# Mixed-expert tail: router gates and shared-expert SiLU moved to ScalarE sigmoid, with the gate computation, second normalisation and router matmul rescheduled

A Trainium2 kernel in raw Bass, reviewed for correctness before it was run.

## The reference

~~~python
import numpy as np
import jax
import jax.numpy as jnp
def _softmax(x, axis=-1):
    return jax.nn.softmax(x, axis=axis)
def _gelu(x):
    return jax.nn.gelu(x, approximate=True)
def _silu(x):
    return jax.nn.silu(x)
def _sigmoid(x):
    return jax.nn.sigmoid(x)
def _layernorm(x, axis=-1, eps=1e-05):
    m = jnp.mean(x, axis=axis, keepdims=True)
    v = jnp.var(x, axis=axis, keepdims=True)
    return (x - m) / jnp.sqrt(v + eps)
def _scatter_add(tgt, idx, src, axis=0):
    return tgt.at[idx].add(src)
def _segment_sum(src, seg, n):
    return jax.ops.segment_sum(src, seg, n)
kernel_name = 'mk_seq_postln_d1_jaxref_r8_d2a7df'
def setup_inputs(seed: int=0):
    np.random.seed(seed)
    _w = jnp.asarray
    def _L0_attn_setup():
        import jax, jax.numpy as jnp
        import numpy as np
        B, N, DIM = (2, 256, 128)
        H = 16
        HD = DIM // H
        key = jax.random.key(seed)
        ks = jax.random.split(key, 4)
        x = jax.random.normal(ks[0], (B, N, DIM), dtype=jnp.float32)
        w_qkv = jax.random.normal(ks[1], (DIM, 3 * DIM), dtype=jnp.float32) / np.sqrt(DIM)
        w_proj = jax.random.normal(ks[2], (DIM, DIM), dtype=jnp.float32) / np.sqrt(DIM)
        b_proj = jax.random.normal(ks[3], (DIM,), dtype=jnp.float32) * 0.01
        return {'x': x, 'w_qkv': w_qkv, 'w_proj': w_proj, 'b_proj': b_proj}
    _L0_attn_in = _L0_attn_setup()
    def _L0_ffn_setup():
        import jax, jax.numpy as jnp
        import numpy as np
        D_MODEL = 128
        H_SHARED = 256
        H_ROUTED = 128
        N_EXPERTS = 8
        TOP_K = 2
        key = jax.random.key(seed)
        ks = jax.random.split(key, 8)
        B, T = (2, 256)
        sc_d = 1.0 / np.sqrt(D_MODEL)
        sc_hs = 1.0 / np.sqrt(H_SHARED)
        sc_hr = 1.0 / np.sqrt(H_ROUTED)
        return {'x': jax.random.normal(ks[0], (B, T, D_MODEL), dtype=jnp.float32), 'router_w': jax.random.normal(ks[1], (N_EXPERTS, D_MODEL), dtype=jnp.float32) * sc_d, 'router_bias': jnp.zeros((N_EXPERTS,), dtype=jnp.float32), 'sw1': jax.random.normal(ks[2], (D_MODEL, H_SHARED), dtype=jnp.float32) * sc_d, 'sw3': jax.random.normal(ks[3], (D_MODEL, H_SHARED), dtype=jnp.float32) * sc_d, 'sw2': jax.random.normal(ks[4], (H_SHARED, D_MODEL), dtype=jnp.float32) * sc_hs, 'ew1': jax.random.normal(ks[5], (N_EXPERTS, D_MODEL, H_ROUTED), dtype=jnp.float32) * sc_d, 'ew2': jax.random.normal(ks[6], (N_EXPERTS, H_ROUTED, D_MODEL), dtype=jnp.float32) * sc_hr}
    _L0_ffn_in = _L0_ffn_setup()
    _d = {'L0_attn_x': _L0_attn_in['x'], 'L0_attn_w_qkv': _L0_attn_in['w_qkv'], 'L0_attn_w_proj': _L0_attn_in['w_proj'], 'L0_attn_b_proj': _L0_attn_in['b_proj'], 'L0_ffn_router_w': _L0_ffn_in['router_w'], 'L0_ffn_router_bias': _L0_ffn_in['router_bias'], 'L0_ffn_sw1': _L0_ffn_in['sw1'], 'L0_ffn_sw3': _L0_ffn_in['sw3'], 'L0_ffn_sw2': _L0_ffn_in['sw2'], 'L0_ffn_ew1': _L0_ffn_in['ew1'], 'L0_ffn_ew2': _L0_ffn_in['ew2']}
    _x0 = _d['L0_attn_x']
    _d['L0_attn_x'] = jax.random.normal(jax.random.fold_in(jax.random.key(seed), 1), (8, 1024, 128), dtype=_x0.dtype)
    del _x0
    return _d
def reference(L0_attn_x, L0_attn_w_qkv, L0_attn_w_proj, L0_attn_b_proj, L0_ffn_router_w, L0_ffn_router_bias, L0_ffn_sw1, L0_ffn_sw3, L0_ffn_sw2, L0_ffn_ew1, L0_ffn_ew2):
    def _L0_attn_ref(x, w_qkv, w_proj, b_proj):
        import jax, jax.numpy as jnp
        import numpy as np
        B, N, DIM = (2, 256, 128)
        H = 16
        HD = DIM // H
        b, n, c = x.shape
        scale = HD ** (-0.5)
        qkv = jnp.einsum('bnc,cd->bnd', x, w_qkv)
        qkv = qkv.reshape(b, n, 3, H, HD).transpose(2, 0, 3, 1, 4)
        q, k, v = (qkv[0], qkv[1], qkv[2])
        q = q * scale
        attn = jnp.einsum('bhnd,bhmd->bhnm', q, k)
        attn = jax.nn.softmax(attn, axis=-1)
        out = jnp.einsum('bhnm,bhmd->bhnd', attn, v)
        out = out.transpose(0, 2, 1, 3).reshape(b, n, c)
        return jnp.einsum('bnc,cd->bnd', out, w_proj) + b_proj
    def _L0_ffn_ref(x, router_w, router_bias, sw1, sw3, sw2, ew1, ew2):
        import jax, jax.numpy as jnp
        import numpy as np
        D_MODEL = 128
        H_SHARED = 256
        H_ROUTED = 128
        N_EXPERTS = 8
        TOP_K = 2
        B, T, C = x.shape
        xf = x.reshape(-1, C)
        shared_out = jax.nn.silu(xf @ sw1) * (xf @ sw3) @ sw2
        s = jax.nn.sigmoid((xf @ router_w.T).astype(jnp.float32))
        sel_scores = s + router_bias.astype(jnp.float32)
        _, topk_idx = jax.lax.top_k(sel_scores, TOP_K)
        s_sel = jnp.take_along_axis(s, topk_idx, axis=1)
        denom = s_sel.sum(axis=1, keepdims=True)
        gates = jnp.where(denom > 1e-09, s_sel / (denom + 1e-09), 1.0 / TOP_K).astype(x.dtype)
        one_hot = jax.nn.one_hot(topk_idx, N_EXPERTS, dtype=x.dtype)
        comb = jnp.einsum('nke,nk->ne', one_hot, gates)
        h = jax.nn.gelu(jnp.einsum('nd,edh->neh', xf, ew1), approximate=False)
        y = jnp.einsum('neh,ehd->ned', h, ew2)
        routed_out = jnp.einsum('ned,ne->nd', y, comb)
        return (shared_out + routed_out).reshape(B, T, C)
    x = L0_attn_x
    x = _layernorm(x + _L0_attn_ref(x, L0_attn_w_qkv, L0_attn_w_proj, L0_attn_b_proj), axis=-1)
    x = _layernorm(x + _L0_ffn_ref(x, L0_ffn_router_w, L0_ffn_router_bias, L0_ffn_sw1, L0_ffn_sw3, L0_ffn_sw2, L0_ffn_ew1, L0_ffn_ew2), axis=-1)
    return x
_drawn_inputs = setup_inputs
def setup_inputs(seed=0):
    import zlib
    import numpy as np
    out = dict(_drawn_inputs(seed))
    spreads = {'L0_ffn_router_bias': (0.0, 0.1)}
    factors = {}
    for name, (base, spread) in spreads.items():
        noise = np.random.default_rng([zlib.crc32(name.encode()), seed]).standard_normal(out[name].shape)
        drawn = base * np.exp(spread * noise) if base else spread * noise
        out[name] = jnp.asarray(drawn.astype(out[name].dtype))
    for name, factor in factors.items():
        out[name] = (out[name] * factor).astype(out[name].dtype)
    return out
~~~

## The kernel before

This version passed the check below.

Parts that the change does not touch are left out, as marked.

~~~python
from contextlib import ExitStack
import concourse.bass as bass
from concourse import mybir
F32 = mybir.dt.float32
BF16 = mybir.dt.bfloat16
ALU = mybir.AluOpType
ACT = mybir.ActivationFunctionType
AX = mybir.AxisListType
P = 128
PARTS = 6
PAIRS_IN_FLIGHT = 3
EXP_SLOTS = 4
LN_EPS = 1e-5
SAFE = 30.0
def count(it, per, k):
    return it * per + k
def wait(eng, sem, value):
    if isinstance(value, int) and value <= 0:
        return
    eng.wait_ge(sem, value)
def rounds(eng, n, body):
    body(0, True, n == 1)
# ... lines 23 to 27 left out
class Chain:
    def __init__(self, eng, sem):
        self.eng, self.sem, self.per, self.lead, self.it, self.k = eng, sem, 0, 0, 0, 0
    def ahead(self):
        self.lead, self.k = self.k, 0
    def begin(self, it, first, missing=0):
        if not first and not self.per:
            self.per, self.lead = self.k + missing, self.lead - missing
        self.it, self.k = it, 0
    def step(self, ins):
        self.k += 1
        ins.then_inc(self.sem, 1)
        self.eng.wait_ge(self.sem, count(self.it, self.per, self.lead + self.k))
def seq_postln_moe_kernel(nc: bass.Bass, xT, x, w_qkv, w_proj, b_proj, router_wT, router_bias,
                          sw1, sw3, sw2, ew1, ew2, out):
    C, T = xT.shape
    N = 1024
    B = T // N
    HEADS = 16
    D = C // HEADS
    E = ew1.shape[0]
    HS = sw1.shape[1]
    SB = HS // P
    NT = N // P
    ROWS = D * PARTS + D
    SHIFT = D * PARTS
    GROUP = 4
    GROUPS = B * HEADS // GROUP
    NC = 512
    CH = N // NC
    scale = float(D) ** -0.5
    ITS = GROUPS // 2
    STEPS = 2 * CH * NT
    CHUNKS = T // NC
    CT = NC // P
    Q_PARTS = (0, 0, 1, 1, 0, 2)
    K_PARTS = (0, 1, 0, 1, 2, 0)
    q_rows = nc.dram_tensor("q_rows", [B * HEADS, ROWS, N], BF16, kind="Internal").ap()
    k_rows = nc.dram_tensor("k_rows", [B * HEADS, SHIFT, N], BF16, kind="Internal").ap()
    with ExitStack() as top:
        def sb(name, shape, dt=F32, ctx=top):
            return ctx.enter_context(nc.sbuf_tensor(name, shape, dt))
        def sem(name, ctx=top):
            return ctx.enter_context(nc.semaphore(name))
        psum = top.enter_context(nc.psum_tensor("psum", [P, 8, NC], F32))
# ... lines 73 to 90 left out
        with ExitStack() as ctx:
# ... lines 92 to 99 left out
            STORES = 2 * PARTS + 1
# ... lines 101 to 134 left out
            def _(sp):
                sp.dma_start(w_sb[:], w_qkv).then_inc(w_in, 16)
                def load_x(it, u):
                    wait(sp, v_mm, count(it, 2, u - 1))
                    sp.dma_start(x_sb[:, u], xT[:, bass.ds((it * 2 + u) * N, N)]).then_inc(x_in[u], 16)
                load_x(0, 0)
# ... lines 141 to 161 left out
            def _(pe):
                pe.wait_ge(w_in, 16)
                def body(it, first, last):
                    for u in range(2):
                        pe.wait_ge(x_in[u], count(it, 16, 16))
                        for s in range(2):
                            wait(pe, qk_out, count(it, 4, 2 * u + s - 1))
                            for c in range(CH):
                                mm = pe.matmul(qk_ps[:, s, c * NC:(c + 1) * NC], w_sb[:, s * C:(s + 1) * C],
                                               x_sb[:, u, c * NC:(c + 1) * NC], start=True, stop=True)
                            mm.then_inc(qk_mm, 1)
                        wait(pe, v_out, count(it, 2, u))
                        for t in range(NT):
                            mm = pe.matmul(v_ps[:, t], x_sb[:, u, t * P:(t + 1) * P], w_sb[:, 2 * C:3 * C],
# ... lines 176 to 182 left out
                def bound_sums(it, u):
                    pe.wait_ge(bound_out, count(it, 2, u + 1))
                    wait(pe, bound_max, count(it, 2, u))
                    for c in range(CH):
                        mm = pe.matmul(b_ps[0:HEADS, c * NC:(c + 1) * NC], head_of[:],
# ... lines 188 to 193 left out
            def _(act):
                def bounds(it, u):
                    v = u % 2
                    act.wait_ge(k_abs_out, count(it, 2, u + 1))
                    wait(act, stored[v], count(it + (u - v) // 2, STORES * 16, 0))
                    act.activation(bound[:, v], qk[:, v, 0], ACT.Abs, scale=k_abs[:, v:v + 1]).then_inc(bound_out, 1)
                def body(it, first, last):
                    for u in range(2):
                        for s in range(2):
                            act.wait_ge(qk_mm, count(it, 4, 2 * u + s + 1))
                            wait(act, bound_out, count(it, 2, u - 1))
                            act.activation(qk[:, u, s], qk_ps[:, s], ACT.Copy,
                                           scale=scale if s == 0 else 1.0).then_inc(qk_out, 1)
                            act.wait_ge(qk_out, count(it, 4, 2 * u + s + 1))
                            if not first:
# ... lines 209 to 213 left out
                        for r in range(2):
                            for h in range(2):
                                ins = act.activation(v_all[:, bass.ds(4 * it + 2 * u + r, 1), h].rearrange(
                                                         "p o t c -> p (o t) c"),
                                                     v_ps[:, :, (2 * r + h) * GROUP * D:(2 * r + h + 1) * GROUP * D],
                                                     ACT.Copy)
                        ins.then_inc(v_out, 1)
                rounds(act, B // 2, body)
                bounds(B // 2 - 1, 1)
            @block.vector
            def _(dve):
# ... lines 225 to 246 left out
                dve.wait_ge(bound_max, B)
                dve.tensor_reduce(b_all[:], b_max[:], AX.X, ALU.max).then_inc(b_step, 1)
                dve.wait_ge(b_step, 1)
                dve.tensor_scalar(above[:], b_all[:], SAFE, None, ALU.is_gt).then_inc(above_out, 1)
                dve.wait_ge(above_mm, 1)
                dve.tensor_copy(loose[:], b_ps[0:1, 0:1]).then_inc(loose_out, 1)
# ... lines 253 to 272 left out
        with ExitStack() as ctx:
# ... lines 274 to 284 left out
            TILES = GROUP * NT
# ... lines 286 to 289 left out
            def _(sp):
                def body(it, first, last):
                    for u in range(2):
                        wait(sp, s_mm, count(it, 2 * TILES, (u - 1) * TILES))
                        load_rows(sp, q_rows, SHIFT, q_sb, u, it, qk_in[u])
                        load_rows(sp, k_rows, SHIFT, k_sb, u, it, qk_in[u])
# ... lines 296 to 298 left out
            def _(pe):
                def body(it, first, last):
                    for u in range(2):
                        pe.wait_ge(qk_in[u], count(it, 64, 64))
                        for i in range(TILES):
                            j, t = divmod(i, NT)
                            pair, hh = divmod(j, 2)
                            rows = slice(64 * hh, 64 * hh + SHIFT)
                            wait(pe, s_max, count(it, 2 * TILES, u * TILES + i - 1))
                            for c in range(CH):
                                mm = pe.matmul(s_ps[:, i % 2, c * NC:(c + 1) * NC],
# ... lines 310 to 312 left out
                        pe.wait_ge(s_max, count(it, 2 * TILES, (u + 1) * TILES))
                        wait(pe, m_split, count(it, 2, u))
                        for t in range(NT):
                            mm = pe.transpose(t_ps[0:GROUP, t * P:(t + 1) * P], mx[:, u, t, :], ident[:])
# ... lines 317 to 320 left out
            def _(dve):
                chain = Chain(dve, m_step)
                def body(it, first, last):
                    chain.begin(it, first)
                    for u in range(2):
# ... lines 326 to 330 left out
                        dve.wait_ge(m_tr, count(it, 2, u + 1))
                        wait(dve, m_store, count(it, 32, 16 * u))
                        chain.step(dve.tensor_copy(shift[:, 0], t_ps[0:GROUP]))
                        chain.step(dve.tensor_tensor(mxT[:, 0], t_ps[0:GROUP], shift[:, 0], ALU.subtract))
# ... lines 335 to 351 left out
        with ExitStack() as ctx:
# ... lines 353 to 367 left out
            PAIRS = 2 * STEPS
            OCH = 2 * CH
# ... lines 370 to 374 left out
            def _(sp):
                def body(it, first, last):
                    for u in range(2):
                        wait(sp, scores, count(it, PAIRS, (u + 1) * PAIRS // 2 - PAIRS))
                        load_rows(sp, q_rows, ROWS, q_sb, u, it, rows_in[u])
                        load_rows(sp, k_rows, SHIFT, k_sb, u, it, rows_in[u])
# ... lines 381 to 388 left out
            def _(pool):
# ... lines 390 to 392 left out
                def body(it, first, last):
                    for u in range(2):
                        wait(pool, pv, count(it, STEPS, (u + 1) * STEPS // 2 - STEPS))
                        src = v_all[:, bass.ds(it, 1), u].rearrange("p o t (j d) -> p (o t) j d", j=GROUP)
                        pool.tensor_copy(v_w[:, u, :, :, 0:D], src).then_inc(v_ready, 1)
                rounds(pool, ITS, body)
            @block.tensor
            def _(pe):
                pe.wait_ge(v_zero, 2)
                def score_pair(it, p):
# ... lines 403 to 406 left out
                    if c == 0 and t == 0 and pair == 0:
                        pe.wait_ge(rows_in[u], count(it + nxt, 64, 64))
                    wait(pe, exps, count(it, PAIRS, last_user(p) + 1))
                    for hh in range(2):
                        rows = slice(64 * hh, 64 * hh + ROWS)
# ... lines 412 to 414 left out
                def weigh(it, s):
# ... lines 416 to 419 left out
                    if t == 0:
                        wait(pe, o_norm, count(it, OCH, o - 1))
                    pe.wait_ge(exps, count(it, PAIRS, 2 * s + 2))
                    for j in range(GROUP):
# ... lines 424 to 434 left out
                def body(it, first, last):
                    for s in range(STEPS):
# ... lines 437 to 439 left out
                        weigh(it, s)
                        if s % NT == 1 and not (first and s < NT):
                            turn(it, s // NT - 1)
                    if last:
# ... lines 444 to 446 left out
            def _(act):
                def body(it, first, last):
                    for p in range(PAIRS):
                        s, pair = divmod(p, 2)
                        act.wait_ge(scores, count(it, PAIRS, p + 1))
                        if pair == 0:
                            wait(act, pv, count(it, STEPS, s - EXP_SLOTS + 1))
                        act.activation(p_sb[:, s % EXP_SLOTS, 2 * pair:2 * pair + 2, :],
                                       psum[:, 2 * slot(p):2 * slot(p) + 2, :], ACT.Exp).then_inc(exps, 1)
                rounds(act, ITS, body)
            @block.vector
            def _(dve):
                def body(it, first, last):
                    for o in range(OCH):
                        dve.wait_ge(pv, count(it, STEPS, NT * (o + 1)))
                        dve.tensor_copy(o_sb[:, o % 2], psum[:, 6 + o % 2]).then_inc(o_out, 1)
                        dve.wait_ge(o_tr, count(it, OCH, o + 1))
                        turned = psum[:, 6 + o % 2, :].rearrange("p (t j r) -> p t j r", t=CT, j=GROUP)
                        dve.reciprocal(r_sb[:], turned[:, :, :, D]).then_inc(recip, 1)
                        dve.wait_ge(recip, count(it, OCH, o + 1))
                        dst = attn_all[:, bass.ds(it, 1), o // CH, o % CH].rearrange(
                            "p o t (j d) -> p (o t) j d", j=GROUP)
                        dve.tensor_tensor(dst, turned[:, :, :, 0:D],
                                          r_sb[:].unsqueeze(3).broadcast_to([P, CT, GROUP, D]),
                                          ALU.mult).then_inc(o_norm, 1)
                rounds(dve, ITS, body)
        mixed_tail(nc, psum, attn_all, ident, x, weights, weights_in, E, ew1.shape[2], SB, out)
def mixed_tail(nc, psum, attn_all, ident, x, weights, weights_in, E, H, SB, out):
    T, C = x.shape
    NC = 512
    CT = NC // P
    CHUNKS = T // NC
    CH = 2
    QUARTERS = attn_all.shape[1] * 2 * CH // CHUNKS
    UPS = 2 * SB + E
    DOWNS = 1 + E
    LAG = 2 * SB + 1
    H_BANKS = (2, 3, 4)
    Y_BANKS = (5, 6, 7)
    with ExitStack() as ctx:
        def sb(name, shape, dt=F32):
            return ctx.enter_context(nc.sbuf_tensor(name, shape, dt))
        def sem(name):
            return ctx.enter_context(nc.semaphore(name))
        before = sb("before", [P, E, E])
        x_t = sb("x_t", [P, 2, CT, C])
        a_t = sb("a_t", [P, 2, CT, C])
        aT = sb("aT", [C, NC])
        u1 = sb("u1", [P, CT, C])
        x1 = sb("x1", [P, 2, CT, C])
        x1T = sb("x1T", [C, 2, NC])
        st_2 = sb("st_2", [P, 2, CT, 6])
        mean_2 = sb("mean_2", [P, 2, CT])
        apart_2 = sb("apart_2", [P, 2, CT])
        ve_2 = sb("ve_2", [P, 2, CT])
        rstd_2 = sb("rstd_2", [P, 2, CT])
        neg_half = sb("neg_half", [P, CT])
        neg = sb("neg", [P, CT, E])
        euler = sb("euler", [P, CT, E])
        power_e = sb("power_e", [P, CT, E])
        sg = sb("sg", [P, CT, E])
        den_s = sb("den_s", [P, CT, E])
        sel = sb("sel", [P, CT, E])
        gt = sb("gt", [P, CT, E, E])
        eq = sb("eq", [P, CT, E, E])
        mask = sb("mask", [P, CT, E])
        sm = sb("sm", [P, CT, E])
        hm = sb("hm", [P, CT, E])
        den = sb("den", [P, CT])
        den1 = sb("den1", [P, CT])
        okd = sb("okd", [P, CT])
        rden = sb("rden", [P, CT])
        half = sb("half", [P, CT])
        comb = sb("comb", [P, 2, CT, E])
        tanh = sb("tanh", [P, 2, NC])
        silu = sb("silu", [P, 2, NC])
        gated = sb("gated", [P, SB, NC])
        act_h = sb("act_h", [H, 3, NC])
        acc = sb("acc", [P, 2, CT, C])
        o_t = sb("o_t", [P, 2, CT, C])
        consts = sem("consts")
        x_in = [sem(f"tx_in{i}") for i in range(2)]
        x_biased = sem("x_biased")
# ... lines 530 to 534 left out
        var_in = [sem(f"var_in{i}") for i in range(2)]
        std_out = [sem(f"std_out{i}") for i in range(2)]
        x1_ready = sem("x1_ready")
        x1_tr = sem("x1_tr")
        x1T_out = sem("x1T_out")
        logits = sem("logits")
        neg_out = sem("neg_out")
        power_out = sem("power_out")
        comb_out = sem("comb_out")
        up = sem("up")
        tanh_out = sem("tanh_out")
        silu_out = sem("silu_out")
        gated_out = sem("gated_out")
        gelu_out = sem("gelu_out")
        down = sem("down")
        added = sem("added")
        dve_step = sem("t_step")
# ... lines 552 to 554 left out
        WEIGHTS = len(weights)
        wp, rw, s1, s3, s2, e1, e2, pbias, rbias = weights
        block = ctx.enter_context(nc.Block())
        ROUNDS = CHUNKS // CH
        def banks(i):
            return psum[:, i].rearrange("p (t c) -> p t c", t=CT)
        @block.sync
        def _(sp):
            def load_x(it, u):
                wait(sp, u_ready, count(it, CH, u - 1))
                sp.dma_start(x_t[:, u], x[bass.ds((it * CH + u) * NC, NC), :].rearrange(
                    "(t p) c -> p t c", p=P)).then_inc(x_in[u], 16)
            load_x(0, 0)
            def body(it, first, last):
                for u in range(CH):
                    if not (last and u == CH - 1):
                        load_x(*((it, u + 1) if u + 1 < CH else (it + 1, 0)))
                    if not (first and u == 0):
                        v = (u - 1) % CH
                        done = it * CH + u - 1
                        sp.wait_ge(normed, count(it, CH, u))
                        sp.dma_start(out[bass.ds(done * NC, NC), :].rearrange("(t p) c -> p t c", p=P),
                                     o_t[:, v]).then_inc(stored[v], 16)
            rounds(sp, ROUNDS, body)
            sp.wait_ge(normed, CHUNKS)
            sp.dma_start(out[(CHUNKS - 1) * NC:, :].rearrange("(t p) c -> p t c", p=P),
                         o_t[:, CH - 1]).then_inc(stored[CH - 1], 16)
            for v in range(CH):
                sp.wait_ge(stored[v], ROUNDS * 16)
        @block.gpsimd
        def _(pool):
            pool.memset(neg_half[:], -0.5).then_inc(consts, 1)
            pool.memset(euler[:], 2.718281828459045).then_inc(consts, 1)
            pool.memset(before[:], 1.0).then_inc(consts, 1)
            pool.wait_ge(consts, 3)
            pool.affine_select(out=before[:], in_=before[:], compare_op=ALU.is_gt, fill=0.0, base=0,
                               pattern=[[1, E], [-1, E]], channel_multiplier=0).then_inc(consts, 1)
            pool.wait_ge(weights_in, 16 * WEIGHTS)
            pool.wait_ge(consts, 4)
            def front(it, u):
                wait(pool, a_tr, count(it, CH, u - 1))
                for g in range(QUARTERS):
                    src = attn_all[:, bass.ds(it * 2 + g // 2, 1), g % 2, u].rearrange("p o t c -> p (o t) c")
                    ins = pool.tensor_copy(a_t[:, u, :, g * (C // QUARTERS):(g + 1) * (C // QUARTERS)], src)
                ins.then_inc(a_ready, 1)
                pool.wait_ge(x_in[u], count(it, 16, 16))
                pool.tensor_tensor(x_t[:, u], x_t[:, u], pbias[:].unsqueeze(1).broadcast_to([P, CT, C]),
                                   ALU.add).then_inc(x_biased, 1)
            def power(it, u, which):
                pool.wait_ge(var_in[which], count(it, CH, u + 1))
                pool.tensor_tensor(rstd_2[:, which], ve_2[:, which], neg_half[:], ALU.pow).then_inc(std_out[which], 1)
            def exponential(it, u):
                pool.wait_ge(neg_out, count(it, CH, u + 1))
                pool.tensor_tensor(power_e[:], euler[:], neg[:], ALU.pow).then_inc(power_out, 1)
            front(0, 0)
            power(0, 0, 0)
            exponential(0, 0)
            def body(it, first, last):
                for u in range(CH):
                    ahead = (it, u + 1) if u + 1 < CH else (it + 1, 0)
                    more = not (last and u == CH - 1)
                    if more:
                        front(*ahead)
                    if more:
                        power(*ahead, 0)
                    if not (first and u == 0):
                        power(it, u - 1, 1)
                    if more:
                        exponential(*ahead)
            rounds(pool, ROUNDS, body)
            power(ROUNDS - 1, CH - 1, 1)
        @block.tensor
        def _(pe):
            pe.wait_ge(weights_in, 16 * WEIGHTS)
            def front_attn(it, u):
                pe.wait_ge(a_ready, count(it, CH, u + 1))
                wait(pe, x1T_out, count(it, CH, u))
                for t in range(CT):
                    mm = pe.transpose(psum[:, 0, t * P:(t + 1) * P], a_t[:, u, t, :], ident[:])
                mm.then_inc(a_tr, 1)
            def front_proj(it, u):
                pe.wait_ge(a_out, count(it, CH, u + 1))
                wait(pe, neg_out, count(it, CH, u))
                for t in range(CT):
                    mm = pe.matmul(psum[:, 1, t * P:(t + 1) * P], aT[:, t * P:(t + 1) * P], wp[:],
                                   start=True, stop=True)
                mm.then_inc(proj, 1)
            def front_turn(it, u):
                pe.wait_ge(x1_ready, count(it, CH, u + 1))
                for t in range(CT):
                    mm = pe.transpose(psum[:, 0, t * P:(t + 1) * P], x1[:, u, t, :], ident[:])
                mm.then_inc(x1_tr, 1)
            def front_router(it, u):
                pe.wait_ge(x1T_out, count(it, CH, u + 1))
                for t in range(CT):
                    mm = pe.matmul(psum[:, 1, t * E:(t + 1) * E], x1T[:, u, t * P:(t + 1) * P], rw[:],
                                   start=True, stop=True)
                mm.then_inc(logits, 1)
            def rise(it, u, n, weights):
                wait(pe, *up_free(it, u, n - 3))
                pe.matmul(psum[:, H_BANKS[n % 3]], weights, x1T[:, u], start=True, stop=True).then_inc(up, 1)
            def up_free(it, u, n):
                if n < 0:
                    u, n = u - 1, n + UPS
                if n < 2 * SB:
                    return gated_out if n % 2 else silu_out, count(it, CH * SB, SB * u + n // 2 + 1)
                return gelu_out, count(it, CH * E, E * u + n - 2 * SB + 1)
            def fall(it, u, n):
                wait(pe, added, count(it, CH * DOWNS, DOWNS * u + n - 2))
                if n == 0:
                    pe.wait_ge(gated_out, count(it, CH * SB, SB * (u + 1)))
                else:
                    pe.wait_ge(gelu_out, count(it, CH * E, E * u + n))
                y = banks(Y_BANKS[n % 3])
                for t in range(CT):
# ... lines 670 to 672 left out
                    else:
                        for s in range(SB):
                            mm = pe.matmul(y[:, t], gated[:, s, tok], s2[:, s], start=(s == 0), stop=(s == SB - 1))
                mm.then_inc(down, 1)
            for stage in (front_attn, front_proj, front_turn, front_router):
                stage(0, 0)
            def body(it, first, last):
                for u in range(CH):
                    ahead = (it, u + 1) if u + 1 < CH else (it + 1, 0)
                    front = [] if last and u == CH - 1 else [front_attn, front_proj, front_turn, front_router]
                    def next_front():
                        if front:
                            front.pop(0)(*ahead)
                    for n in range(UPS):
                        if n < 2 * SB:
                            rise(it, u, n, (s3 if n % 2 else s1)[:, n // 2 * P:(n // 2 + 1) * P])
                        else:
                            rise(it, u, n, e1[:, n - 2 * SB])
                        if n in (1, 2 * SB - 1, UPS - 4, UPS - 3):
                            next_front()
                        if n >= LAG:
                            fall(it, u, n - LAG)
                        elif n < DOWNS + LAG - UPS and not (first and u == 0):
                            fall(it, u - 1, n + UPS - LAG)
                if last:
                    for n in range(UPS - LAG, DOWNS):
                        fall(it, CH - 1, n)
            rounds(pe, ROUNDS, body)
        @block.scalar
        def _(act):
            def take_attn(it, u):
                act.wait_ge(a_tr, count(it, CH, u + 1))
                wait(act, proj, count(it, CH, u))
                act.activation(aT[:], psum[:, 0], ACT.Copy).then_inc(a_out, 1)
            def take_x1T(it, u):
                act.wait_ge(x1_tr, count(it, CH, u + 1))
                wait(act, up, count(it, CH * UPS, UPS * (u - 1)))
                act.activation(x1T[:, u], psum[:, 0], ACT.Copy).then_inc(x1T_out, 1)
            take_attn(0, 0)
            take_x1T(0, 0)
            def body(it, first, last):
                for u in range(CH):
                    ahead = (it, u + 1) if u + 1 < CH else (it + 1, 0)
                    more = not (last and u == CH - 1)
                    for s in range(SB):
                        act.wait_ge(up, count(it, CH * UPS, UPS * u + 2 * s + 1))
                        wait(act, silu_out, count(it, CH * SB, SB * u + s - 1))
                        act.activation(tanh[:, s % 2], psum[:, H_BANKS[2 * s % 3]], ACT.Tanh,
                                       scale=0.5).then_inc(tanh_out, 1)
                        if s == 0 and more:
                            take_attn(*ahead)
                    for e in range(E):
                        if e == E // 2 + 1 and more:
                            take_x1T(*ahead)
                        act.wait_ge(up, count(it, CH * UPS, UPS * u + 2 * SB + e + 1))
                        user = e - 3 if e >= 3 else max(range(e, E, 3)) - E - 1
                        wait(act, down, count(it, CH * DOWNS, DOWNS * u + user + 2))
                        act.activation(act_h[:, e % 3], psum[:, H_BANKS[(2 * SB + e) % 3]],
                                       ACT.Gelu).then_inc(gelu_out, 1)
            rounds(act, ROUNDS, body)
        @block.vector
        def _(dve):
            dve.wait_ge(weights_in, 16 * WEIGHTS)
            dve.wait_ge(consts, 4)
            chain = Chain(dve, dve_step)
            NORM_STEPS = 3
            def statistics(which, src):
                st, mean, apart, ve = (x[:, which] for x in (st_2, mean_2, apart_2, ve_2))
                for t in range(CT):
                    ins = dve.bn_stats(st[:, t], src[:, t])
                chain.step(ins)
                (mean_e, var_e), (mean_o, var_o) = ((st[:, :, 3 * i + 1], st[:, :, 3 * i + 2]) for i in range(2))
                dve.tensor_tensor(mean, mean_e, mean_o, ALU.add)
                dve.tensor_tensor(apart, mean_e, mean_o, ALU.subtract)
                chain.step(dve.tensor_tensor(ve, var_e, var_o, ALU.add))
                dve.tensor_scalar(mean, mean, 0.5, None, ALU.mult)
                dve.tensor_scalar(ve, ve, 1.0 / C, LN_EPS, ALU.mult, ALU.add)
                chain.step(dve.scalar_tensor_tensor(out=apart, in0=apart, scalar=0.25, in1=apart,
                                                    op0=ALU.mult, op1=ALU.mult))
                dve.tensor_tensor(ve, ve, apart, ALU.add).then_inc(var_in[which], 1)
            def normalise(it, u, which, src, dst, done):
                dve.wait_ge(std_out[which], count(it, CH, u + 1))
                for t in range(CT):
                    ins = dve.tensor_scalar(dst[:, t], src[:, t], mean_2[:, which, t:t + 1],
                                            rstd_2[:, which, t:t + 1], ALU.subtract, ALU.mult)
                ins.then_inc(done, 1)
            def first_sum(it, u):
                dve.wait_ge(proj, count(it, CH, u + 1))
                dve.wait_ge(x_biased, count(it, CH, u + 1))
                dve.tensor_tensor(u1[:], banks(1), x_t[:, u], ALU.add).then_inc(u_ready, 1)
                dve.wait_ge(u_ready, count(it, CH, u + 1))
                statistics(0, u1)
            def first_norm(it, u):
                normalise(it, u, 0, u1, x1[:, u], x1_ready)
            def last_norm(it, u):
                v = u % CH
                wait(dve, stored[v], count(it + (u - v) // CH, 16, 0))
                normalise(it, u, 1, acc[:, v], o_t[:, v], normed)
            def negate(it, u):
                dve.wait_ge(logits, count(it, CH, u + 1))
                dve.tensor_scalar(neg[:], psum[:, 1, 0:CT * E].rearrange("p (t e) -> p t e", e=E), -1.0, 87.0,
                                  ALU.mult, ALU.min).then_inc(neg_out, 1)
            def gates(it, u):
                s = sg[:]
                dve.wait_ge(power_out, count(it, CH, u + 1))
                chain.step(dve.tensor_scalar(den_s[:], power_e[:], 1.0, None, ALU.add))
                chain.step(dve.reciprocal(s, den_s[:]))
                chain.step(dve.tensor_tensor(sel[:], s, rbias[:].unsqueeze(1).broadcast_to([P, CT, E]), ALU.add))
                one = sel[:].unsqueeze(3).broadcast_to([P, CT, E, E])
                other = sel[:].unsqueeze(2).broadcast_to([P, CT, E, E])
                dve.tensor_tensor(gt[:], other, one, ALU.is_gt)
                chain.step(dve.tensor_tensor(eq[:], other, one, ALU.is_equal))
                chain.step(dve.tensor_tensor(eq[:], eq[:], before[:].unsqueeze(1).broadcast_to([P, CT, E, E]),
                                             ALU.mult))
                chain.step(dve.tensor_tensor(gt[:], gt[:], eq[:], ALU.add))
                chain.step(dve.tensor_reduce(mask[:], gt[:], AX.X, ALU.add))
                chain.step(dve.tensor_scalar(mask[:], mask[:], 1.5, None, ALU.is_lt))
                chain.step(dve.tensor_tensor(sm[:], mask[:], s, ALU.mult))
                chain.step(dve.tensor_reduce(den[:], sm[:], AX.X, ALU.add))
                dve.tensor_scalar(okd[:], den[:], 1e-9, None, ALU.is_gt)
                chain.step(dve.tensor_scalar(den1[:], den[:], 1e-9, None, ALU.add))
                dve.tensor_scalar(half[:], okd[:], -0.5, 0.5, ALU.mult, ALU.add)
                chain.step(dve.reciprocal(rden[:], den1[:]))
                dve.tensor_tensor(hm[:], mask[:], half[:].unsqueeze(2).broadcast_to([P, CT, E]), ALU.mult)
                chain.step(dve.tensor_tensor(rden[:], rden[:], okd[:], ALU.mult))
                chain.step(dve.tensor_tensor(sm[:], sm[:], rden[:].unsqueeze(2).broadcast_to([P, CT, E]), ALU.mult))
                dve.tensor_tensor(comb[:, u], sm[:], hm[:], ALU.add).then_inc(comb_out, 1)
                dve.wait_ge(comb_out, count(it, CH, u + 1))
            def add_expert(it, u, n):
                dve.wait_ge(down, count(it, CH * DOWNS, DOWNS * u + n + 1))
                y, v = banks(Y_BANKS[n % 3]), u % CH
                if n == 0:
                    dve.tensor_tensor(acc[:, v], y, x1[:, v], ALU.add).then_inc(added, 1)
                else:
                    for t in range(CT):
                        ins = dve.scalar_tensor_tensor(out=acc[:, v, t], in0=y[:, t], scalar=comb[:, v, t, n - 1:n],
                                                       in1=acc[:, v, t], op0=ALU.mult, op1=ALU.add)
                    ins.then_inc(added, 1)
                dve.wait_ge(added, count(it, CH * DOWNS, DOWNS * u + n + 1))
            first_sum(0, 0)
            first_norm(0, 0)
            negate(0, 0)
            gates(0, 0)
            chain.ahead()
            def body(it, first, last):
                chain.begin(it, first, NORM_STEPS)
                for u in range(CH):
                    ahead = (it, u + 1) if u + 1 < CH else (it + 1, 0)
                    more = not (last and u == CH - 1)
                    begun = not (first and u == 0)
                    late = list(range(UPS - LAG, DOWNS)) if begun else []
                    for s in range(SB):
                        if late:
                            add_expert(it, u - 1, late.pop(0))
                        dve.wait_ge(tanh_out, count(it, CH * SB, SB * u + s + 1))
                        dve.scalar_tensor_tensor(out=silu[:, s % 2], in0=tanh[:, s % 2], scalar=1.0,
                                                 in1=psum[:, H_BANKS[2 * s % 3]], op0=ALU.add,
                                                 op1=ALU.mult).then_inc(silu_out, 1)
                        dve.wait_ge(silu_out, count(it, CH * SB, SB * u + s + 1))
                        dve.wait_ge(up, count(it, CH * UPS, UPS * u + 2 * s + 2))
                        wait(dve, down, count(it, CH * DOWNS, DOWNS * (u - 1) + 1))
                        dve.scalar_tensor_tensor(out=gated[:, s], in0=silu[:, s % 2], scalar=0.5,
                                                 in1=psum[:, H_BANKS[(2 * s + 1) % 3]], op0=ALU.mult,
                                                 op1=ALU.mult).then_inc(gated_out, 1)
                    assert not late
                    if more:
                        first_sum(*ahead)
                    if begun:
                        statistics(1, acc[:, (u - 1) % CH])
                    if more:
                        first_norm(*ahead)
                    if begun:
                        last_norm(it, u - 1)
                    add_expert(it, u, 0)
                    for n in range(1, UPS - LAG):
                        if n == UPS - LAG - 2 and more:
                            negate(*ahead)
                        add_expert(it, u, n)
                    if more:
                        gates(*ahead)
                if last:
                    for n in range(UPS - LAG, DOWNS):
                        add_expert(it, CH - 1, n)
                    statistics(1, acc[:, CH - 1])
                    last_norm(it, CH - 1)
            rounds(dve, ROUNDS, body)
def kernel(L0_attn_x, L0_attn_w_qkv, L0_attn_w_proj, L0_attn_b_proj, L0_ffn_router_w, L0_ffn_router_bias,
# ... lines 860 to 878 left out
    args = [nc.dram_tensor(f"in_{k}", a.shape, mybir.dt.from_np(a.dtype), kind="ExternalInput").ap()
            for k, a in arrays.items()]
    out = nc.dram_tensor("result", x.shape, F32, kind="ExternalOutput").ap()
# ... lines 882 to 885 left out
~~~

## The change

The router's sigmoid is now one ScalarE `Sigmoid` activation straight from the logits bank into a two-slot `sg`. It replaces a VectorE negate, a GpSimd power and a VectorE add and reciprocal. The shared expert's SiLU likewise uses `Sigmoid` and two plain multiplies instead of the tanh identity. The gates of a chunk are computed inside that chunk's own round, so `comb` needs one slot. The second layernorm of the previous chunk moves behind the third expert addition, where VectorE has slack.

~~~diff
--- before.py
+++ after.py
@@ -500,26 +500,23 @@
         apart_2 = sb("apart_2", [P, 2, CT])
         ve_2 = sb("ve_2", [P, 2, CT])
         rstd_2 = sb("rstd_2", [P, 2, CT])
         neg_half = sb("neg_half", [P, CT])
-        neg = sb("neg", [P, CT, E])
-        euler = sb("euler", [P, CT, E])
-        power_e = sb("power_e", [P, CT, E])
-        sg = sb("sg", [P, CT, E])
-        den_s = sb("den_s", [P, CT, E])
+        sg = sb("sg", [P, 2, CT, E])
         sel = sb("sel", [P, CT, E])
         gt = sb("gt", [P, CT, E, E])
         eq = sb("eq", [P, CT, E, E])
+        rank = sb("rank", [P, CT, E])
         mask = sb("mask", [P, CT, E])
         sm = sb("sm", [P, CT, E])
         hm = sb("hm", [P, CT, E])
         den = sb("den", [P, CT])
         den1 = sb("den1", [P, CT])
         okd = sb("okd", [P, CT])
         rden = sb("rden", [P, CT])
         half = sb("half", [P, CT])
-        comb = sb("comb", [P, 2, CT, E])
-        tanh = sb("tanh", [P, 2, NC])
+        comb = sb("comb", [P, CT, E])
+        sig = sb("sig", [P, 2, NC])
         silu = sb("silu", [P, 2, NC])
         gated = sb("gated", [P, SB, NC])
         act_h = sb("act_h", [H, 3, NC])
         acc = sb("acc", [P, 2, CT, C])
@@ -537,13 +534,12 @@
         x1_ready = sem("x1_ready")
         x1_tr = sem("x1_tr")
         x1T_out = sem("x1T_out")
         logits = sem("logits")
-        neg_out = sem("neg_out")
-        power_out = sem("power_out")
+        sig_out = sem("sig_out")
         comb_out = sem("comb_out")
         up = sem("up")
-        tanh_out = sem("tanh_out")
+        sig_h = sem("sig_h")
         silu_out = sem("silu_out")
         gated_out = sem("gated_out")
         gelu_out = sem("gelu_out")
         down = sem("down")
@@ -583,15 +579,14 @@
                 sp.wait_ge(stored[v], ROUNDS * 16)
         @block.gpsimd
         def _(pool):
             pool.memset(neg_half[:], -0.5).then_inc(consts, 1)
-            pool.memset(euler[:], 2.718281828459045).then_inc(consts, 1)
             pool.memset(before[:], 1.0).then_inc(consts, 1)
-            pool.wait_ge(consts, 3)
+            pool.wait_ge(consts, 2)
             pool.affine_select(out=before[:], in_=before[:], compare_op=ALU.is_gt, fill=0.0, base=0,
                                pattern=[[1, E], [-1, E]], channel_multiplier=0).then_inc(consts, 1)
             pool.wait_ge(weights_in, 16 * WEIGHTS)
-            pool.wait_ge(consts, 4)
+            pool.wait_ge(consts, 3)
             def front(it, u):
                 wait(pool, a_tr, count(it, CH, u - 1))
                 for g in range(QUARTERS):
                     src = attn_all[:, bass.ds(it * 2 + g // 2, 1), g % 2, u].rearrange("p o t c -> p (o t) c")
@@ -602,14 +597,10 @@
                                    ALU.add).then_inc(x_biased, 1)
             def power(it, u, which):
                 pool.wait_ge(var_in[which], count(it, CH, u + 1))
                 pool.tensor_tensor(rstd_2[:, which], ve_2[:, which], neg_half[:], ALU.pow).then_inc(std_out[which], 1)
-            def exponential(it, u):
-                pool.wait_ge(neg_out, count(it, CH, u + 1))
-                pool.tensor_tensor(power_e[:], euler[:], neg[:], ALU.pow).then_inc(power_out, 1)
             front(0, 0)
             power(0, 0, 0)
-            exponential(0, 0)
             def body(it, first, last):
                 for u in range(CH):
                     ahead = (it, u + 1) if u + 1 < CH else (it + 1, 0)
                     more = not (last and u == CH - 1)
@@ -618,10 +609,8 @@
                     if more:
                         power(*ahead, 0)
                     if not (first and u == 0):
                         power(it, u - 1, 1)
-                    if more:
-                        exponential(*ahead)
             rounds(pool, ROUNDS, body)
             power(ROUNDS - 1, CH - 1, 1)
         @block.tensor
         def _(pe):
@@ -633,9 +622,9 @@
                     mm = pe.transpose(psum[:, 0, t * P:(t + 1) * P], a_t[:, u, t, :], ident[:])
                 mm.then_inc(a_tr, 1)
             def front_proj(it, u):
                 pe.wait_ge(a_out, count(it, CH, u + 1))
-                wait(pe, neg_out, count(it, CH, u))
+                wait(pe, sig_out, count(it, CH, u))
                 for t in range(CT):
                     mm = pe.matmul(psum[:, 1, t * P:(t + 1) * P], aT[:, t * P:(t + 1) * P], wp[:],
                                    start=True, stop=True)
                 mm.then_inc(proj, 1)
@@ -687,9 +676,9 @@
                         if n < 2 * SB:
                             rise(it, u, n, (s3 if n % 2 else s1)[:, n // 2 * P:(n // 2 + 1) * P])
                         else:
                             rise(it, u, n, e1[:, n - 2 * SB])
-                        if n in (1, 2 * SB - 1, UPS - 4, UPS - 3):
+                        if n in (1, 2 * SB - 1, UPS - 4, UPS - 2):
                             next_front()
                         if n >= LAG:
                             fall(it, u, n - LAG)
                         elif n < DOWNS + LAG - UPS and not (first and u == 0):
@@ -707,19 +696,24 @@
             def take_x1T(it, u):
                 act.wait_ge(x1_tr, count(it, CH, u + 1))
                 wait(act, up, count(it, CH * UPS, UPS * (u - 1)))
                 act.activation(x1T[:, u], psum[:, 0], ACT.Copy).then_inc(x1T_out, 1)
+            def route(it, u):
+                act.wait_ge(logits, count(it, CH, u + 1))
+                wait(act, comb_out, count(it, CH, u - 1))
+                act.activation(sg[:, u], psum[:, 1, 0:CT * E].rearrange("p (t e) -> p t e", e=E),
+                               ACT.Sigmoid).then_inc(sig_out, 1)
             take_attn(0, 0)
             take_x1T(0, 0)
             def body(it, first, last):
                 for u in range(CH):
                     ahead = (it, u + 1) if u + 1 < CH else (it + 1, 0)
                     more = not (last and u == CH - 1)
+                    route(it, u)
                     for s in range(SB):
                         act.wait_ge(up, count(it, CH * UPS, UPS * u + 2 * s + 1))
                         wait(act, silu_out, count(it, CH * SB, SB * u + s - 1))
-                        act.activation(tanh[:, s % 2], psum[:, H_BANKS[2 * s % 3]], ACT.Tanh,
-                                       scale=0.5).then_inc(tanh_out, 1)
+                        act.activation(sig[:, s % 2], psum[:, H_BANKS[2 * s % 3]], ACT.Sigmoid).then_inc(sig_h, 1)
                         if s == 0 and more:
                             take_attn(*ahead)
                     for e in range(E):
                         if e == E // 2 + 1 and more:
@@ -732,9 +726,9 @@
             rounds(act, ROUNDS, body)
         @block.vector
         def _(dve):
             dve.wait_ge(weights_in, 16 * WEIGHTS)
-            dve.wait_ge(consts, 4)
+            dve.wait_ge(consts, 3)
             chain = Chain(dve, dve_step)
             NORM_STEPS = 3
             def statistics(which, src):
                 st, mean, apart, ve = (x[:, which] for x in (st_2, mean_2, apart_2, ve_2))
@@ -767,53 +761,46 @@
             def last_norm(it, u):
                 v = u % CH
                 wait(dve, stored[v], count(it + (u - v) // CH, 16, 0))
                 normalise(it, u, 1, acc[:, v], o_t[:, v], normed)
-            def negate(it, u):
-                dve.wait_ge(logits, count(it, CH, u + 1))
-                dve.tensor_scalar(neg[:], psum[:, 1, 0:CT * E].rearrange("p (t e) -> p t e", e=E), -1.0, 87.0,
-                                  ALU.mult, ALU.min).then_inc(neg_out, 1)
             def gates(it, u):
-                s = sg[:]
-                dve.wait_ge(power_out, count(it, CH, u + 1))
-                chain.step(dve.tensor_scalar(den_s[:], power_e[:], 1.0, None, ALU.add))
-                chain.step(dve.reciprocal(s, den_s[:]))
+                s = sg[:, u]
+                dve.wait_ge(sig_out, count(it, CH, u + 1))
                 chain.step(dve.tensor_tensor(sel[:], s, rbias[:].unsqueeze(1).broadcast_to([P, CT, E]), ALU.add))
                 one = sel[:].unsqueeze(3).broadcast_to([P, CT, E, E])
                 other = sel[:].unsqueeze(2).broadcast_to([P, CT, E, E])
                 dve.tensor_tensor(gt[:], other, one, ALU.is_gt)
                 chain.step(dve.tensor_tensor(eq[:], other, one, ALU.is_equal))
                 chain.step(dve.tensor_tensor(eq[:], eq[:], before[:].unsqueeze(1).broadcast_to([P, CT, E, E]),
                                              ALU.mult))
                 chain.step(dve.tensor_tensor(gt[:], gt[:], eq[:], ALU.add))
-                chain.step(dve.tensor_reduce(mask[:], gt[:], AX.X, ALU.add))
-                chain.step(dve.tensor_scalar(mask[:], mask[:], 1.5, None, ALU.is_lt))
-                chain.step(dve.tensor_tensor(sm[:], mask[:], s, ALU.mult))
+                chain.step(dve.tensor_reduce(rank[:], gt[:], AX.X, ALU.add))
+                chain.step(dve.scalar_tensor_tensor(out=sm[:], in0=rank[:], scalar=1.5, in1=s,
+                                                    op0=ALU.is_lt, op1=ALU.mult))
                 chain.step(dve.tensor_reduce(den[:], sm[:], AX.X, ALU.add))
+                dve.tensor_scalar(mask[:], rank[:], 1.5, None, ALU.is_lt)
                 dve.tensor_scalar(okd[:], den[:], 1e-9, None, ALU.is_gt)
                 chain.step(dve.tensor_scalar(den1[:], den[:], 1e-9, None, ALU.add))
                 dve.tensor_scalar(half[:], okd[:], -0.5, 0.5, ALU.mult, ALU.add)
                 chain.step(dve.reciprocal(rden[:], den1[:]))
                 dve.tensor_tensor(hm[:], mask[:], half[:].unsqueeze(2).broadcast_to([P, CT, E]), ALU.mult)
                 chain.step(dve.tensor_tensor(rden[:], rden[:], okd[:], ALU.mult))
                 chain.step(dve.tensor_tensor(sm[:], sm[:], rden[:].unsqueeze(2).broadcast_to([P, CT, E]), ALU.mult))
-                dve.tensor_tensor(comb[:, u], sm[:], hm[:], ALU.add).then_inc(comb_out, 1)
+                dve.tensor_tensor(comb[:], sm[:], hm[:], ALU.add).then_inc(comb_out, 1)
                 dve.wait_ge(comb_out, count(it, CH, u + 1))
             def add_expert(it, u, n):
                 dve.wait_ge(down, count(it, CH * DOWNS, DOWNS * u + n + 1))
                 y, v = banks(Y_BANKS[n % 3]), u % CH
                 if n == 0:
                     dve.tensor_tensor(acc[:, v], y, x1[:, v], ALU.add).then_inc(added, 1)
                 else:
                     for t in range(CT):
-                        ins = dve.scalar_tensor_tensor(out=acc[:, v, t], in0=y[:, t], scalar=comb[:, v, t, n - 1:n],
+                        ins = dve.scalar_tensor_tensor(out=acc[:, v, t], in0=y[:, t], scalar=comb[:, t, n - 1:n],
                                                        in1=acc[:, v, t], op0=ALU.mult, op1=ALU.add)
                     ins.then_inc(added, 1)
                 dve.wait_ge(added, count(it, CH * DOWNS, DOWNS * u + n + 1))
             first_sum(0, 0)
             first_norm(0, 0)
-            negate(0, 0)
-            gates(0, 0)
             chain.ahead()
             def body(it, first, last):
                 chain.begin(it, first, NORM_STEPS)
                 for u in range(CH):
@@ -823,34 +810,29 @@
                     late = list(range(UPS - LAG, DOWNS)) if begun else []
                     for s in range(SB):
                         if late:
                             add_expert(it, u - 1, late.pop(0))
-                        dve.wait_ge(tanh_out, count(it, CH * SB, SB * u + s + 1))
-                        dve.scalar_tensor_tensor(out=silu[:, s % 2], in0=tanh[:, s % 2], scalar=1.0,
-                                                 in1=psum[:, H_BANKS[2 * s % 3]], op0=ALU.add,
-                                                 op1=ALU.mult).then_inc(silu_out, 1)
+                        dve.wait_ge(sig_h, count(it, CH * SB, SB * u + s + 1))
+                        dve.tensor_tensor(silu[:, s % 2], psum[:, H_BANKS[2 * s % 3]], sig[:, s % 2],
+                                          ALU.mult).then_inc(silu_out, 1)
                         dve.wait_ge(silu_out, count(it, CH * SB, SB * u + s + 1))
                         dve.wait_ge(up, count(it, CH * UPS, UPS * u + 2 * s + 2))
                         wait(dve, down, count(it, CH * DOWNS, DOWNS * (u - 1) + 1))
-                        dve.scalar_tensor_tensor(out=gated[:, s], in0=silu[:, s % 2], scalar=0.5,
-                                                 in1=psum[:, H_BANKS[(2 * s + 1) % 3]], op0=ALU.mult,
-                                                 op1=ALU.mult).then_inc(gated_out, 1)
+                        dve.tensor_tensor(gated[:, s], psum[:, H_BANKS[(2 * s + 1) % 3]], silu[:, s % 2],
+                                          ALU.mult).then_inc(gated_out, 1)
                     assert not late
                     if more:
                         first_sum(*ahead)
-                    if begun:
-                        statistics(1, acc[:, (u - 1) % CH])
+                    gates(it, u)
                     if more:
                         first_norm(*ahead)
-                    if begun:
-                        last_norm(it, u - 1)
                     add_expert(it, u, 0)
                     for n in range(1, UPS - LAG):
-                        if n == UPS - LAG - 2 and more:
-                            negate(*ahead)
                         add_expert(it, u, n)
-                    if more:
-                        gates(*ahead)
+                        if n == 2 and begun:
+                            statistics(1, acc[:, (u - 1) % CH])
+                        if n == 3 and begun:
+                            last_norm(it, u - 1)
                 if last:
                     for n in range(UPS - LAG, DOWNS):
                         add_expert(it, CH - 1, n)
                     statistics(1, acc[:, CH - 1])
~~~

## The check

The check is the build for the chip, then a run in the instruction-level simulator with its race detector on. The run must end, and the outputs must be finite and agree with the reference within bounds. The ways it can end:

A. it passes
B. a data race: two accesses to the same memory (SBUF, PSUM or DRAM) that nothing orders, a PSUM bank conflict among them
C. a semaphore race: a wait that different increments can meet, or an increment or clear that is not ordered with a wait and can change what the wait sees
D. deadlock or hang: instructions wait on each other for ever, whether the build finds the cycle, the simulator stops, or the run times out
E. NaN or inf turns up in an output or on the way
F. wrong values: finite, but they differ from the reference by more than the check allows
G. a read of memory that was never written or still holds another tile's data, or an access out of bounds
H. the build refuses the kernel: no space, an operand or instruction that the hardware rules do not allow, or a check of the builder such as low-precision accumulation
I. the chip stops the program with an error

## The review, before the run

Constants: `ROUNDS`=8, `CH`=2, `UPS`=12, `DOWNS`=9, `LAG`=5. Call the chunk index i = 2·it+u.

**PSUM bank 1 (new reader: ScalarE).**
- `route(i)` waits `logits` ≥ i+1 before it reads.
- The next writer, `front_proj(i+1)`, has `wait(pe, sig_out, count(it, CH, u))`, which is i+1, so routes 0..i are done.
- `first_sum(i+1)` reads after `proj`, so the two readers never overlap.
- `front_router(i)` overwrites the projection only after `x1T_out`, which follows `x1_ready` and hence `u_ready`. Safe.

**`sg`.** `route(i)` waits `comb_out` ≥ i−1, so `gates(i-2)`, the last reader of that slot, has finished. For i=0 and i=1 the value is ≤0 and the wait is skipped. Safe.

**`comb`, now one slot.** Experts 7 and 8 of chunk i−1 are added in the `late.pop(0)` loop before `gates(it, u)`, and `add_expert` ends by waiting on `added`. `late` has two entries and `SB` is 2. Readers of chunk i come after the `comb_out` wait. Safe.

**`sig`, `silu`, `gated`.**
- `sig` slot s waits `silu_out` ≥ 2i+s−1, its previous reader.
- `rise` frees the H bank on `silu_out` or `gated_out`, both after the last read.
- `gated` keeps its `down` wait.
- Each multiply has a single PSUM input.

**Chain counts.** `gates` now has 11 steps.
- Prologue: 3 steps, so `lead`=3.
- Round 0: 3+11 for u=0, then 3+11+3 for u=1, which is 31. So `per`=31+3=34 and `lead`=0.
- Increments before round 1: 3+31=34. Each middle round adds 34.
- The last round counts its own `k`. `NORM_STEPS` is still right because only one `statistics(1, …)` is missing in round 0.

**Same-engine RAW inside `gates`.** `rank`, `sm` and `den` are stepped. `mask` and `okd` are issued before the stepped `den1`, and `half` before the stepped reciprocal. All are complete when `hm` reads them.

**Second norm moved.** `acc[(i-1)%2]` is complete after the late additions of round i. It is read by `statistics` at n=2 and `last_norm` at n=3, and overwritten only by `add_expert(i+1, 0)` on the same engine. `mean_2[:, 1]` and `ve_2[:, 1]` are rewritten only after `last_norm(i-2)`.

**Deadlock, the place deserving least trust.**
- PE blocks at n=8 in `front_turn(i+1)` for `x1_ready`. VectorE reaches `first_norm(i+1)` after SiLU s=0,1 (rises 0–3), the late additions (falls at n=0,1), `first_sum` (projection at n=3) and `gates(i)`. `gates(i)` needs `route(i)`, whose logits came at n=10 of the previous PE round. Nothing needs PE past n=3.
- ScalarE stops before gelu e=5 for `x1_tr`, which PE issues at n=8. Rise 8 needs only gelu e=1.
- `front_router` at n=10 waits for that copy. Rise 10 needs only gelu e=3.
- GpSimd's `power(i-1, 1)` now waits for n=2 of VectorE round i and delays `front(i+2)`. That is first needed at PE n=1 of the next round. Its predecessor `power(i+1, 0)` is fed by `first_sum`, which comes earlier on VectorE.
- SP's wait on `normed` ≥ i delays `load_x(i+2)`, needed only a round later. `load_x(i+1)` precedes it.
- Fall 7 needs addition 4, which follows `last_norm(i-1)`. That needs only the GpSimd power and an older store. No cycle.

**`consts`.** Two memsets, a wait for 2, the select, then waits for 3 on GpSimd and VectorE. Consistent.

**Numerics.** h·sigmoid(h) equals the old half-tanh form. `(rank < 1.5)·s` equals mask times s. A rough sigmoid could flip a near-tied top-2 choice. The Trainium skill's page "ScalarE: Activation LUTs" gives sigmoid a 40-ULP generation budget, which is about 2.4e-6 near 0.5, so flips should be very rare. `Sigmoid` and `Gelu` may need table switches, which cost time, not correctness.

Shapes of `sg[:, u]`, the logits view and `comb[:, t, n-1:n]` agree.

Chances: A 89, B 3, C 1, D 2, E 0.5, F 2.5, G 0.5, H 1, I 0.5.
Forecast: A

## The result

The version passed the check.

## Why

The run shows that the build, the race detector and the comparison all accept this version. The reasons below come from the code. Chunk i = 2·it+u, and no variant named here was run.

**`comb` with one slot.** In VectorE's round for chunk i, `add_expert(it, u - 1, late.pop(0))` comes before `gates(it, u)`. `late` holds experts 7 and 8, and the loop over `SB` = 2 takes both. Each addition waits on `added`, so the old weights are finished with before they are overwritten. Calling `gates` ahead of that loop would weight two experts of chunk i−1 with chunk i's gates. All of it is on one engine with the waits on `added` and `comb_out` between the accesses, so the likely sign is wrong values rather than a race.

**`sg` and bank 1.** `front_proj(i+1)` waits for `sig_out` ≥ i+1, so `route(i)` has left bank 1. `a_out` covers this as well, because ScalarE issues `take_attn(i+1)` after `route(i)`.

For `sg`, `wait(act, comb_out, count(it, CH, u - 1))` covers the slot's last reader, `gates(i-2)`. A longer path is stronger. `logits` for chunk i needs `x1T_out`, that needs `x1_tr`, and that needs `first_norm(i)`, which VectorE issues after `gates(i-1)`. By this reading the second slot is spare.

**The `Chain` counts.** `gates` has 11 steps and `statistics` has 3.
- The prologue makes 3 steps.
- Round 0 makes 14 for u=0 and 17 for u=1, which is 31.
- `begin` then sets `per` = 31+3 = 34 and `lead` = 3−3 = 0.
- The semaphore stands at 34 when round 1 starts, and every middle round adds 34.

With `missing` left at 0, `per` would be 31 and `lead` 3. Round 1 would still match, at 34+k. Round 2 would wait for 65+k with the semaphore already at 68, so its first waits would pass early and the chained reads would lose their protection.

**`consts`.** Removing `euler` leaves two memsets and the select, so the count ends at 3. Both users now wait for 3. One `wait_ge(consts, 4)` left behind would never be met.

**Progress.** `gates(i)` now stands before `first_norm(i+1)`, so the next `x1` depends on `route(i)`. Its logits were issued at n=10 of PE's previous round, or in the prologue for chunk 0. PE's first wait that depends on `gates(i)` is at n=8 in `front_turn`. To reach `first_norm(i+1)`, VectorE needs from that PE round rises 0–3, falls 7 and 8 of chunk i−1, and the transposes and projection issued at n=1 and n=3. All of these come before that wait, so it closes no cycle.

**The moved second norm.** `acc[:, (u - 1) % CH]` is read at n=2 and n=3 of round i. It is next written by `add_expert(i+1, 0)`, later on the same engine. `last_norm` waits for an older store and for the GpSimd power. That power waits for the `statistics` issued at n=2 and follows `front(i+1)` and `power(i+1, 0)` in GpSimd's order, and nothing those two need comes later on VectorE than `first_sum(i+1)`.

**SiLU.** The old pair computed 0.5·(tanh(h/2)+1)·h, which is h·sigmoid(h). Both the `+1` and the 0.5 were removed. Keeping the 0.5 in the `gated` product would have halved the shared expert's output.

**Not settled.** The pass gives no error margin, so it does not show how close any top-2 choice came to flipping. Part of `rounds`, three lines of `fall` and some declarations are left out, and they are taken to be as the passing version used them.

## On a chip

The ScalarE activation page of the Trainium skill says sigmoid comes from a fitted table with a 40-ULP generation target, so near-tied router scores could be ordered differently on a chip if the simulator evaluates sigmoid otherwise. Nothing shown says how the simulator computes it, and this version was not run on a chip.

## The review in hindsight

The forecast was right. The deciding step was following each engine past the point where the others wait, including "Nothing needs PE past n=3", together with the chain arithmetic that gave `per`=34 and `lead`=0. The placement of `gates` after the two late additions was also found, and that is what allows a single `comb` slot.

Two points could be sharper. For `sg` and bank 1 the review stopped at the explicit `comb_out` and `sig_out` waits. It did not see that program order on ScalarE and VectorE, together with the `a_out` wait and the semaphore path from `first_norm` to `logits`, already gives the same orderings, which would have made those verdicts firmer.

The numerics line "so flips should be very rare" rests on a table-generation budget with no estimate of how often the second and third scores lie that close. The pass agrees with it but does not measure it.

## What to carry to other kernels

When a stage moves from the end of one round to the middle of the next, list every reader of its single-slot outputs and check that the last of them comes before the new write: in code order with a completion wait or an explicit drain between them if it is on the same engine, through a semaphore if it is on another. Then recount every semaphore target computed from a step count, for the prologue, the first round and the middle rounds, since an error in the period may first show in the third round. When an initialising instruction is removed, recount every wait on its semaphore, on all engines.
